# A change to a kernel

A Trainium2 kernel in raw Bass. Each change is traced through the code before it is run; then its result is given, and at the end why.

## The inputs

From the reference program:

~~~python
kernel_name = 'mk_lm_tower_d1_tok_ids512_r4_483175'
~~~

The reference program's inputs, by name, type and shape:

~~~text
x: int32 [2, 1024]
L0_tok_emb_table: float32 [125, 128]
L0_tok_conv_w: float32 [128, 4, 2]
L0_attn_Wq: float32 [512, 128]
L0_attn_Wk: float32 [512, 128]
L0_attn_Wv: float32 [512, 128]
L0_attn_Wo: float32 [128, 512]
L0_ffn_ln_g: float32 [128]
L0_ffn_ln_b: float32 [128]
L0_ffn_attn_w: float32 [128, 128]
L0_ffn_attn_b: float32 [128]
L0_ffn_gate_w: float32 [8, 128]
L0_ffn_fc1_w: float32 [8, 512, 128]
L0_ffn_fc1_b: float32 [8, 512]
L0_ffn_fc2_w: float32 [8, 128, 512]
L0_ffn_fc2_b: float32 [8, 128]
L0_ffn_next_w: float32 [128, 128]
L0_ffn_next_b: float32 [128]
~~~

## The kernel

This version passes the check below. Parts that the changes do not touch are left out, as marked.

~~~python
from contextlib import ExitStack
import concourse.bass as bass
from concourse import mybir
F32 = mybir.dt.float32
F32R = mybir.dt.float32r
I32 = mybir.dt.int32
ALU = mybir.AluOpType
ACT = mybir.ActivationFunctionType
AX = mybir.AxisListType
C = 128
B, S = 2, 1024
HEADS, D = 8, 64
PAIRS = HEADS // 2
STEPS = B * PAIRS
CHUNK = 128
NCH = B * S // CHUNK
KCH = S // CHUNK
GROUP = 4
NG = NCH // GROUP
E, HID = 8, 512
HC = HID // 128
DUOS = B * E // 2
TAPS = 2
EPS = 1e-5
SCALE = float(D) ** -0.5
BANK = 512
SLOTS = 3
UNITS = 2 * KCH
PARTS = KCH
TILES = KCH
CONV_BANK = (0, 1, 6, 7)
MAXES = [(v, qc, keys) for v in range(STEPS) for qc in range(KCH) for keys in range(2)]
AHEAD = 12
ROW_COUNT = 16 * 2 * GROUP
WARM_START = 7
IDS_BANK = (4, 5, 6, 7)
VOCAB_ROWS = 128
EARLY_EXPERTS, LATE_EXPERTS = range(4), range(4, E)
LATE_FEATURES = ("features",)
PROLOGUE = ([("k", 0), ("q", 0)] + [("max", *m) for m in MAXES[:6]] + [LATE_FEATURES]
            + [("max", *m) for m in MAXES[6:AHEAD]])
VALUES_BEHIND = {("q", 0): (0, 1), ("max", *MAXES[2]): (2, 3, 4, 5), ("max", *MAXES[5]): (6, 7),
                 ("max", *MAXES[7]): (8, 9, 10, 11), ("max", *MAXES[10]): (12, 13, 14, 15)}
EXP_TABLE_BEHIND = ("max", *MAXES[6])
FFN_ITEMS = {(STEPS - 1, 0): [("wo",)], (STEPS - 1, 3): [("nt",)], (STEPS - 1, 5): [("xa",)], (STEPS - 1, 6): [("last den", 0)]}
PREFILLED = (2, 4, 6)
UNFILLED = ((0, 2, 0), (STEPS - 1, 4, 0), (STEPS - 1, 4, 1))
def units_of(s, part):
    return [(s, 2 * (part % 4) + i, part // 4) for i in range(2)]
def beside_values(s, part):
    items = []
    if part == 0 and s + 1 < STEPS:
        items += [("k", s + 1), ("q", s + 1)]
    if part == 3 and s > 0:
        items.append(("den", s - 1))
    return items + FFN_ITEMS.get((s, part), [])
def part_items(s, part):
    maxes = [("max", *m) for m in MAXES[AHEAD + 2 * (s * PARTS + part):][:2]]
    items = maxes[:1]
    items += [("exp", *u) for u in units_of(s, part)] + maxes[1:]
    beside = beside_values(s, part)
    items += beside
    if part % 4 < 3:
        items.append(("fill", *units_of(s, part + 1)[0]))
    if s > 0 or part > 0:
        items += [("pv", *u) for u in units_of(*divmod(s * PARTS + part - 1, PARTS))]
    if part == 0 and s > 0:
        items.append(("o", s - 1, 1))
    if part == 4:
        items += [("o", s, 0)] * (s + 1 < STEPS) + [("inv", s - 1)] * (s > 0)
    if s == STEPS - 1 and part in (1, 2, 3):
        items.append(("norms", part))
    return items
def step_items(s):
    items = [item for part in range(PARTS) for item in part_items(s, part)]
    if s == STEPS - 1:
        items += [("join",)] + [("pv", *u) for u in units_of(s, PARTS - 1)] + [("hidden",), ("last den", 1)]
    return items
NO_SLOT = ("join", "hidden", "pv", "o", "inv", "norms", "fill")
def numbered(items, first):
    n = first
    for item in items:
        if item[0] in NO_SLOT:
            yield item, None
        else:
            yield item, n
            n += 1
STEP_ITEMS = [step_items(s) for s in range(STEPS)]
FIRST = [len(PROLOGUE)]
for items_of_step in STEP_ITEMS:
    FIRST.append(FIRST[-1] + len([i for i in items_of_step if i[0] not in NO_SLOT]))
ALL_ITEMS = PROLOGUE + [i for items_of_step in STEP_ITEMS for i in items_of_step if i[0] not in NO_SLOT]
FIRST_SLOT, LATE_SLOT, SUMS_SLOT = ((FIRST[-1] - 3 + i) % SLOTS for i in range(3))
def unit(s, kc, half):
    return s * UNITS + half * KCH + kc
WHOLE_SLOT = ("exp", "max", "k", "q")
FILLED = [item[1:] for n, item in enumerate(ALL_ITEMS)
          if item[0] == "exp" and item[2] in PREFILLED and item[1:] not in UNFILLED and ALL_ITEMS[n - SLOTS][0] in WHOLE_SLOT]
def filled_up_to(turn):
    return len([u for u in FILLED if 2 * u[0] + u[2] <= turn])
def tile_added(s, kc):
    return s // 2 * (KCH - 1) + (kc - 1 if kc > 1 else kc + 1)
def sums_made(s, half):
    return s // 2 * (KCH - 1) + (KCH - 3 if (s, half) == (STEPS - 1, 1) else KCH - 1)
def build(nc, x, tables, w_in, wo_in, small_in, next_b, fc_in, out):
    VOCAB = VOCAB_ROWS
    with ExitStack() as ctx:
        def sem(name):
            return ctx.enter_context(nc.semaphore(name))
        def sb(name, shape, dt=F32, scope=ctx):
            return scope.enter_context(nc.sbuf_tensor(name, shape, dt))
        slots = [ctx.enter_context(nc.psum_tensor(f"slot{i}", [128, 2 * BANK], F32)) for i in range(SLOTS)]
        acc_o = ctx.enter_context(nc.psum_tensor("acc_o", [128, 2 * BANK], F32))
        def bank(k):
            t = slots[k // 2] if k < 2 * SLOTS else acc_o
            return t[:, (k % 2) * BANK:(k % 2 + 1) * BANK]
        ident = sb("ident", [128, 128])
        ones = sb("ones", [128, D])
# ... lines 119 to 139 left out
        with ExitStack() as att:
# ... lines 141 to 146 left out
            def operands(p, scope):
                return [sb(f"{name}{p}", [128, S], F32R, scope) for name in ("q_round", "q_rest", "k_round", "k_rest", "max_rows_of")]
            probs = [sb(f"probs{i}", [128, 2, BANK], F32, att) for i in range(TILES)]
            half_maxes = sb("half_maxes", [128, 2, KCH, 2], F32, att)
            maxes = sb("maxes", [128, 2, KCH], F32R, att)
            max_planes = [sb(f"max_plane{i}", [128, 2 * BANK], F32, att) for i in range(2)]
            minus_rows = sb("minus_rows", [128, CHUNK], F32R, att)
            odd_operands = operands(1, att)
            with ExitStack() as early:
                xR = sb("xR", [C, B * S], F32R, early)
                xL = sb("xL", [C, B * S], F32R, early)
                q_round, q_rest, k_round, k_rest, max_rows_of = zip(operands(0, early), odd_operands)
                wR = sb("wR", [C, 2, PAIRS, 2 * D], F32R, early)
                wL = sb("wL", [C, 2, PAIRS, 2 * D], F32R, early)
# ... lines 161 to 166 left out
        hidT = [wide[i].rearrange("p (e r n) -> p e r n", e=2, r=HC) for i in range(2)]
        yT = [wide[2][:, i * 2 * CHUNK:(i + 1) * 2 * CHUNK] for i in range(2)]
        z_pre = [wide[2][:, (i + 2) * 2 * CHUNK:(i + 3) * 2 * CHUNK].rearrange("p (e c) -> p e c", e=2) for i in range(2)]
        z_act = [wide[3][:, i * 2 * CHUNK:(i + 1) * 2 * CHUNK].rearrange("p (e c) -> p e c", e=2) for i in range(2)]
        out_sb = [wide[3][:, (i + 2) * 2 * CHUNK:(i + 3) * 2 * CHUNK].rearrange("p (e c) -> p e c", e=2) for i in range(2)]
        flat = attn_out[:, :, :].rearrange("p s n -> p (s n)")
        h0 = flat[:, 0:NCH * C].rearrange("p (t c) -> p t c", c=C)
        x1 = flat[:, NCH * C:2 * NCH * C].rearrange("p (t c) -> p t c", c=C)
        PAD = 2 * NCH * C
        onehot = flat[:, PAD:PAD + B * (S + 1)].rearrange("p (b n) -> p b n", b=B)
        ids_rows = residual[0:NG, 0:GROUP, :].rearrange("p t c -> p (t c)")
        ids_whole, row_select = xL[0:NG, 0:BANK], xL[0:NG, BANK:BANK + NG]
        vflat = v_all[:, :, :, :].rearrange("p s k d -> p (s k d)")
# ... lines 180 to 182 left out
        def expert(e):
            return fc_early[:, e] if e in EARLY_EXPERTS else fc_late[:, e - LATE_EXPERTS[0]]
        fc1_b_col = small[:, 2 * C:2 * C + E * HC]
        fc2_b_col = small[:, 2 * C + 32:2 * C + 40]
# ... lines 187 to 206 left out
        maxed = sem("maxed")
        max_joined = sem("max_joined")
        rows_loaded = sem("rows_loaded")
        rows_stored, plane_loaded, filled_in = sem("rows_stored"), sem("plane_loaded"), sem("filled_in")
        summed = [[sem(f"summed_{p}_{half}") for half in ("low", "high")] for p in ("even", "odd")]
        den_copied = sem("den_copied")
# ... lines 213 to 229 left out
        last_out_made = sem("last_out_made")
        def release(item):
            kind = item[0]
            if kind == "exp":
                return exped, unit(*item[1:]) + 1
            if kind in "qk":
                return split, 2 * item[1] + (1 if kind == "k" else 2)
            if kind == "max":
                return maxed, MAXES.index(item[1:]) + 1
            if kind == "features":
                return x_rest, NG
            if kind == "wo":
                return h1_made, 2
            if kind == "nt":
                return normT_made, 1
            if kind == "xa":
                return xa_made, 2
            return (inverted, STEPS + item[1]) if kind == "last den" else (den_copied, item[1] + 1)
        def head_rows(h):
            return slice(h * D, (h + 1) * D)
        last_pair = sums[STEPS % 2][0]
        duo_slots, late_slot = (slots[FIRST_SLOT], slots[SUMS_SLOT]), slots[LATE_SLOT]
        rows_dram = nc.dram_tensor("rows_scratch", [2, 2, BANK], F32, kind="Internal").ap()
        inv_dram = nc.dram_tensor("inv_scratch", [128, 2 * S // 128], F32, kind="Internal").ap()
        out_d = out.rearrange("b (j e p) c -> b j p e c", e=2, p=CHUNK)
        block = ctx.enter_context(nc.Block())
        @block.sync
        def _(sp):
            sp.dma_start(ids_rows.bitcast(I32), x.rearrange("b (g n) -> (b g) n", g=NG // B)).then_inc(ids_loaded, 16)
            sp.wait_ge(w_loaded, 48)
            sp.dma_start(small[:, :], small_in).then_inc(small_loaded, 16)
            sp.dma_start(next_b_row[:, :], next_b.rearrange("(a c) -> a c", a=1).partition_broadcast(128)
                         .rearrange("p a c -> p (a c)")).then_inc(small_loaded, 16)
            sp.dma_start(woT[:, :, :], wo_in).then_inc(wo_loaded, 16)
            def spread(s):
                sp.wait_ge(den_copied, s + 1)
                sp.dma_start(den_flat[:, :], den_sb[0:128:32, :]).then_inc(den_spread, 16)
                sp.wait_ge(inverted, s + 1)
                sp.dma_start(inv_dram[:, :], inv_flat[:, :]).then_inc(inv_stored, 16)
                sp.wait_ge(inv_stored, s * 16 + 16)
                if s > 0:
                    sp.wait_ge(normalised, s)
                for h in range(2):
                    sp.dma_start(inv_sb[h * D:(h + 1) * D, :],
                                 inv_dram[h * 64:(h + 1) * 64, :].rearrange("(a p) n -> a (p n)", a=1)
                                 .partition_broadcast(D).rearrange("p a n -> p (a n)")).then_inc(inv_loaded, 16)
            def max_rows(v, half):
                i = 2 * v + half
                if i > 0:
                    sp.wait_ge(max_joined, GROUP + i)
                if i > 0:
                    sp.wait_ge(rows_loaded, ROW_COUNT * i)
                for c in range(GROUP):
                    qc = half * GROUP + c
                    if i == 0:
                        sp.wait_ge(max_joined, c + 1)
                    for h in range(2):
                        sp.dma_start(max_rows_of[v % 2][h * D:h * D + 1, qc * CHUNK:(qc + 1) * CHUNK].bitcast(F32),
                                     maxes[:, h, qc:qc + 1].bitcast(F32)).then_inc(rows_loaded, 16)
                sp.wait_ge(rows_loaded, ROW_COUNT * (i + 1))
                if i > 1:
                    sp.wait_ge(plane_loaded, 16 * (i - 1))
                sp.dma_start(rows_dram[half], max_rows_of[v % 2][0:128:D, half * BANK:(half + 1) * BANK].bitcast(F32)).then_inc(rows_stored, 16)
                sp.wait_ge(rows_stored, 16 * i + 16)
                if i > 1:
                    sp.wait_ge(filled_in, filled_up_to(i - 2))
                sp.dma_start(max_planes[half][:, :], rows_dram[half:half + 1].rearrange("a h n -> a (h n)").partition_broadcast(128)
                             .rearrange("p a n -> p (a n)")).then_inc(plane_loaded, 16)
            def load_experts(which, loaded):
                for e in which:
                    sp.dma_start(expert(e), fc_in[e]).then_inc(loaded, 16)
            sp.wait_ge(pads_made, 1)
            max_rows(0, 0)
            early, late = list(EARLY_EXPERTS), list(LATE_EXPERTS)
            for s in range(STEPS):
                max_rows(s, 1)
                if s > 0:
                    spread(s - 1)
                if s + 1 < STEPS:
                    max_rows(s + 1, 0)
                if s == PAIRS:
                    sp.wait_ge(pv_done, unit(PAIRS, 0, 0))
                if s in (PAIRS, PAIRS + 1):
                    load_experts(early[s % PAIRS * 2:][:2], fc_loaded[0])
                elif s == STEPS - 2:
                    sp.wait_ge(split, 2 * STEPS)
                    load_experts(late[:2], fc_loaded[1])
            load_experts(late[2:], fc_loaded[1])
            for d in range(DUOS):
                if d < DUOS - 1:
                    sp.wait_ge(out_made, d + 1)
                else:
                    sp.wait_ge(last_out_made, 1)
                sp.dma_start(out_d[d // (DUOS // B), d % (DUOS // B)], out_sb[d % 2]).then_inc(out_stored[d % 2], 16)
            for stored in out_stored:
                sp.wait_ge(stored, 16 * DUOS // 2)
        @block.tensor
        def _(pe):
            def keep_warm(count, to):
                for _ in range(count):
                    pe.matmul(to[:, 0:128], ident[:, :], ident[:, :], start=True, stop=True)
            pe.wait_ge(consts_made, 1)
            keep_warm(WARM_START, bank(2))
            pe.wait_ge(ids_made, 1)
            for g in range(NG):
                pe.matmul(bank(IDS_BANK[g]), row_select[:, g:g + 1].broadcast_to([NG, 128]), ids_whole,
                          start=True, stop=True).then_inc(ids_spread, 1)
            pe.wait_ge(tables_loaded, 16)
            pe.matmul(bank(3)[:, 0:TAPS * C], embT, convT, start=True, stop=True).then_inc(folded_ready, 1)
            def conv(b):
                for g in range(b * NG // B, (b + 1) * NG // B):
                    pe.wait_ge(onehot_made, (g + 2) if b == 0 else NG + 1)
                    for j in range(GROUP):
                        c0 = (g * GROUP + j) * CHUNK - b * S
                        for t in range(TAPS):
                            last = pe.matmul(bank(CONV_BANK[g])[:, j * C:(j + 1) * C], onehot[:, b, c0 + t:c0 + t + CHUNK],
                                             folded[:, t * C:(t + 1) * C], start=(t == 0), stop=(t == TAPS - 1))
                    last.then_inc(conv_filled, 1)
# ... lines 348 to 350 left out
            def x_to_features(g, to):
                for j in range(GROUP):
                    last = pe.transpose(to[:, j * CHUNK:(j + 1) * CHUNK], x1[:, g * GROUP + j, :], ident[:, :])
                return last
            def values(t):
                if t == 0:
                    pe.wait_ge(wv_rest, 1)
                    pe.wait_ge(h0_made, NG)
                elif t == KCH:
                    pe.wait_ge(x_rest, NG)
                if t >= 2:
                    pe.wait_ge(v_sb, t - 1)
                rows = slice(t * CHUNK, (t + 1) * CHUNK)
                for i, (xs, ws) in enumerate(((xR, wvR), (xL, wvR), (xR, wvL))):
                    last = pe.matmul(bank(6 + t % 2), xs[:, rows], ws[:, :], start=(i == 0), stop=(i == 2))
                last.then_inc(v_filled, 1)
            for g in range(NG // B):
                pe.wait_ge(x_normed, GROUP * (g + 1))
                x_to_features(g, bank(CONV_BANK[g])).then_inc(xt_filled, 1)
            def prep_item(item, slot):
# ... lines 371 to 374 left out
                if kind in "qk":
                    w = "qk".index(kind)
                    for half in range(2):
                        if v == 0 and kind == "k":
                            pe.wait_ge(x_rest, half + 1)
                        cols = slice(v // PAIRS * S + half * BANK, v // PAIRS * S + (half + 1) * BANK)
# ... lines 381 to 383 left out
                elif kind == "features":
                    pe.wait_ge(x_late_normed, 1)
                    for g in range(NG // B, NG):
                        last = x_to_features(g, slot[:, g % (NG // B) * BANK:(g % (NG // B) + 1) * BANK])
                else:
                    _, _, qc, half = item
                    if qc == 0 and half == 0:
                        pe.wait_ge(rounded, 2 * v + 2)
                    for h in range(2):
                        last = pe.matmul(slot[:, h * BANK:(h + 1) * BANK],
                                         q_round[p][head_rows(h), qc * CHUNK:(qc + 1) * CHUNK],
                                         k_round[p][head_rows(h), half * BANK:(half + 1) * BANK], start=True, stop=True)
                last.then_inc(filled, 1)
            def wo_half(b, half, slot):
                for j in range(half * GROUP, (half + 1) * GROUP):
                    for r in range(PAIRS):
                        last = pe.matmul(slot[:, j * C:(j + 1) * C], attn_out[:, b * PAIRS + r, j * CHUNK:(j + 1) * CHUNK],
                                         woT[:, r, :], start=(r == 0), stop=(r == PAIRS - 1))
                return last
            def norm_transposed(b, slot):
                pe.wait_ge(n2_made, KCH * (b + 1))
                for j in range(KCH):
                    last = pe.transpose(slot[:, j * CHUNK:(j + 1) * CHUNK], normed2[:, j, :], ident[:, :])
                return last
            def xa_half(b, half, slot):
                cols = slice(half * BANK, (half + 1) * BANK)
                if half == 0:
                    pe.wait_ge(normT_made, b + 1)
                    pe.wait_ge(n1_made, KCH * (b + 1))
                pe.matmul(slot[:, cols], attn_wT, normT[:, cols], start=True, stop=False, skip_group_check=True)
                for j in range(half * GROUP, (half + 1) * GROUP):
                    last = pe.matmul(slot[:, j * CHUNK:(j + 1) * CHUNK], h1n[:, j, :], ident[:, :],
                                     start=False, stop=True, skip_group_check=True)
                return last
            def ffn_item(item, slot):
                kind = item[0]
                if kind == "wo":
                    pe.wait_ge(normalised, PAIRS)
                    pe.wait_ge(wo_loaded, 16)
                    wo_half(0, 0, slot)
                    last = wo_half(0, 1, slot)
                elif kind == "nt":
                    last = norm_transposed(0, slot)
                else:
                    pe.wait_ge(small_loaded, 32)
                    xa_half(0, 0, slot)
                    last = xa_half(0, 1, slot)
                last.then_inc(filled, 1)
            def scores(item, slot):
                _, s, kc, half = item
                p, keys, cols = s % 2, slice(kc * CHUNK, (kc + 1) * CHUNK), slice(half * BANK, (half + 1) * BANK)
                if kc == 0 and half == 0:
                    pe.wait_ge(split, 2 * s + 2)
                terms = [(k_round[p], q_round[p]), (k_round[p], q_rest[p]), (k_rest[p], q_round[p])]
                ahead = item[1:] in FILLED
                if not ahead:
                    terms.append((minus_rows, max_rows_of[p]))
                for i, (ks, qs) in enumerate(terms):
                    if i == 3 and kc == 0:
                        pe.wait_ge(rows_loaded, ROW_COUNT * (2 * s + half + 1))
                    for h in range(2):
                        stationary = ks[head_rows(h), :] if i == 3 else ks[head_rows(h), keys]
                        last = pe.matmul(slot[:, h * BANK:(h + 1) * BANK], stationary, qs[head_rows(h), cols],
                                         start=(i == 0 and not ahead), stop=(i == len(terms) - 1), skip_group_check=ahead)
                last.then_inc(filled, 1)
            def weigh_values(item):
                _, s, kc, half = item
                cols = slice(half * BANK, (half + 1) * BANK)
                pe.wait_ge(exped, unit(s, kc, half) + 1)
                if kc == 0 and s > 0:
                    pe.wait_ge(o_copied, 2 * s - 1 + half)
                for h in range(2):
                    last = pe.matmul(acc_o[head_rows(h), cols], v_all[:, s, kc, head_rows(h)],
                                     probs[unit(s, kc, half) % TILES][:, h, :], start=(kc == 0), stop=(kc == KCH - 1))
                last.then_inc(pv_done, 1)
            def denominators(s, slot):
                for half in range(2):
                    pe.wait_ge(summed[s % 2][half], sums_made(s, half))
                for half in range(2):
                    for h in range(2):
                        quad = 32 * (2 * h + half)
                        last = pe.matmul(slot[quad:quad + 32, 0:BANK], ones[:, 0:32], sums[s % 2][half][:, h, :], start=True, stop=True)
                last.then_inc(filled, 1)
            def last_denominators(half, slot):
                s = STEPS - 1
                parts = [sums[s % 2][half]]
                pe.wait_ge(summed[s % 2][half], sums_made(s, half))
                if half == 1:
                    pe.wait_ge(joined, 1)
                    parts.append(last_pair)
                for h in range(2):
                    for i, part in enumerate(parts):
                        last = pe.matmul(slot[head_rows(h), 0:BANK], ones[:, :], part[:, h, :],
                                         start=(i == 0), stop=(i == len(parts) - 1))
                last.then_inc(filled, 1)
            def hidden(d):
                if d == 0:
                    for loaded, experts in zip(fc_loaded, (EARLY_EXPERTS, LATE_EXPERTS)):
                        pe.wait_ge(loaded, 16 * len(experts))
                    pe.wait_ge(*release(ALL_ITEMS[-3]))
                    pe.wait_ge(xa_made, 2)
                elif d == 1:
                    pe.wait_ge(inverted, STEPS + 1)
                elif d in (DUOS // B, DUOS // B + DUOS // B // 2):
                    pe.wait_ge(xa_made, 2 + 1 + (d > DUOS // B))
                if d >= 2:
                    pe.wait_ge(hid_made, 2 * HC * (d - 1))
                slot = duo_slots[d % 2][:, :].rearrange("p (e r n) -> p e r n", e=2, r=HC)
                for i in range(2):
                    b, e = d // (DUOS // B), d % (DUOS // B) * 2 + i
                    toks = slice(b * S + e * CHUNK, b * S + (e + 1) * CHUNK)
                    for r in range(HC):
                        last = pe.matmul(slot[:, i, r], expert(e)[:, 0, r, :], xaT[:, toks], start=True, stop=True)
                last.then_inc(hid_filled, 1)
            def second(d):
                pe.wait_ge(hid_made, 2 * HC * (d + 1))
                if d >= 2:
                    pe.wait_ge(z_biased, d - 1)
                for i in range(2):
                    e = d % (DUOS // B) * 2 + i
                    o = (d % 2) * BANK + i * CHUNK
                    for r in range(HC):
                        last = pe.matmul(acc_o[:, o:o + CHUNK], expert(e)[:, 1, r, :], hidT[d % 2][:, i, r, :],
                                         start=(r == 0), stop=(r == HC - 1))
                last.then_inc(y_filled, 1)
            def third(d):
                pe.wait_ge(y_made, d + 1)
                for i in range(2):
                    o = (d % 2) * BANK + 2 * CHUNK + i * C
                    last = pe.matmul(acc_o[:, o:o + C], yT[d % 2][:, i * CHUNK:(i + 1) * CHUNK], next_wT,
                                     start=True, stop=True)
                last.then_inc(z_filled, 1)
            for n, item in enumerate(PROLOGUE):
# ... lines 517 to 524 left out
            for s in range(STEPS):
                for item, n in numbered(STEP_ITEMS[s], FIRST[s]):
# ... lines 527 to 532 left out
                    slot = slots[n % SLOTS]
                    if item[0] == "exp" and item[1:] in FILLED:
                        pe.wait_ge(filled_in, FILLED.index(item[1:]) + 1)
                    else:
                        pe.wait_ge(*release(ALL_ITEMS[n - SLOTS]))
                    if item[0] == "exp":
# ... lines 539 to 543 left out
                    elif item[0] in ("wo", "nt", "xa"):
                        ffn_item(item, slot)
                    else:
                        prep_item(item, slot)
            def late_wo(half):
                pe.wait_ge(last_normalised, half + 1)
                wo_half(1, half, late_slot).then_inc(wo_filled, 1)
# ... lines 551 to 573 left out
        def _(act):
# ... lines 575 to 579 left out
            def relu(g):
                act.wait_ge(conv_filled, g + 1)
                act.activation(h0[:, g * GROUP:(g + 1) * GROUP, :],
                               bank(CONV_BANK[g]).rearrange("p (t c) -> p t c", c=C), ACT.Relu).then_inc(h0_made, 1)
            def x_round(g, source):
                act.copy(xR[:, g * BANK:(g + 1) * BANK], source).then_inc(x_rounded, 1)
            def x_sqrt(g):
                own = slice(g * GROUP % KCH, g * GROUP % KCH + GROUP)
                act.wait_ge(x_aggr, GROUP * (g + 1))
                act.activation(std[:, 0, own], mv[:, own, 1], ACT.Sqrt, bias=eps[:, 0:1]).then_inc(x_std, 1)
            act.wait_ge(w_loaded, 48)
# ... lines 591 to 602 left out
            def act_item(item, n):
# ... lines 604 to 618 left out
                elif kind in "qk":
                    act.wait_ge(filled, n + 1)
                    act.copy((q_round if kind == "q" else k_round)[item[1] % 2][:, :], slot[:, :]).then_inc(rounded, 1)
                elif kind == "den":
                    act.wait_ge(filled, n + 1)
# ... lines 624 to 633 left out
            def ln_sqrt(b):
                act.wait_ge(ln_aggr, KCH * (b + 1))
                act.activation(std[:, 0, :], mv[:, :, 1], ACT.Sqrt, bias=eps[:, 0:1]).then_inc(ln_std, 1)
                act.activation(std[:, 1, :], mv[:, :, 1], ACT.Sqrt, scale=1.0 + EPS,
                               bias=eps_squared[:, 0:1]).then_inc(ln_std, 1)
            def early_norms(which, dst, done):
                for j in range(KCH):
                    act.activation(dst[:, j, :], residual[:, j, :], ACT.Identity, bias=shift[:, which, j:j + 1],
                                   scale=rstd[:, which, j:j + 1]).then_inc(done, 1)
            def norm_t(b, slot):
                if b == 0:
                    act.wait_ge(small_loaded, 32)
                act.activation(normT[:, :], slot[:, :], ACT.Identity, bias=b_col, scale=g_col).then_inc(normT_made, 1)
            def xa_copy(b, half, slot):
                act.activation(xaT[:, b * S + half * BANK:b * S + (half + 1) * BANK], slot[:, half * BANK:(half + 1) * BANK],
                               ACT.Identity, bias=attn_b_col).then_inc(xa_made, 1)
            def value_copy(t):
                b, kc = divmod(t, KCH)
                act.wait_ge(v_filled, t + 1)
                act.copy(v_all[:, b * PAIRS:(b + 1) * PAIRS, kc, :],
                         bank(6 + t % 2).rearrange("p (r d) -> p r d", r=PAIRS)).then_inc(v_sb, 1)
            def fill(unit_item):
                _, s, kc, half = unit_item
                n = ALL_ITEMS.index(("exp", s, kc, half))
                act.wait_ge(*release(ALL_ITEMS[n - SLOTS]))
                act.wait_ge(plane_loaded, 16 * (2 * s + half) + 16)
                act.activation(slots[n % SLOTS][:, :], max_planes[half][:, :], ACT.Copy, scale=-1.0).then_inc(filled_in, 1)
            def o_copy(s, half):
                cols = slice(half * BANK, (half + 1) * BANK)
                if s == 0 and half == 0:
                    act.wait_ge(residual_made, NG)
                act.wait_ge(pv_done, unit(s, KCH - 1, half) + 1)
                act.copy(attn_out[:, s, cols], acc_o[:, cols]).then_inc(o_copied, 1)
# ... lines 667 to 675 left out
            for s in range(STEPS):
                for item, n in numbered(STEP_ITEMS[s], FIRST[s]):
                    if item[0] == "fill" and item[1:] in FILLED:
                        fill(item)
                    elif item[0] == "o":
                        o_copy(item[1], item[2])
# ... lines 682 to 690 left out
            def gelu_hidden(d):
                act.wait_ge(hid_filled, d + 1)
                if d >= 2:
                    act.wait_ge(y_filled, d - 1)
                slot = duo_slots[d % 2][:, :].rearrange("p (e r n) -> p e r n", e=2, r=HC)
                for i in range(2):
                    e = d % (DUOS // B) * 2 + i
                    for r in range(HC):
                        act.activation(hidT[d % 2][:, i, r, :], slot[:, i, r], ACT.Gelu,
                                       bias=fc1_b_col[:, e * HC + r:e * HC + r + 1]).then_inc(hid_made, 1)
            def gelu_z(d):
                act.wait_ge(z_biased, d + 1)
                if d >= 2:
                    act.wait_ge(out_made, d - 1)
                act.activation(z_act[d % 2], z_pre[d % 2], ACT.Gelu).then_inc(z_made, 1)
            def late_norm_t():
                act.wait_ge(nt_filled, 1)
                norm_t(1, late_slot)
            def late_xa():
                for half in range(2):
                    act.wait_ge(xa_filled, half + 1)
                    xa_copy(1, half, late_slot)
# ... lines 713 to 728 left out
        def _(dve):
# ... lines 730 to 736 left out
            def make_onehot(g):
                b, first = g // (NG // B), g % (NG // B) * BANK
                dve.wait_ge(ids_spread, g + 1)
                dve.tensor_scalar(onehot[:, b, 1 + first:1 + first + BANK], bank(IDS_BANK[g]), iota_f[:, 0:1], None,
                                  ALU.is_equal).then_inc(onehot_made, 1)
# ... lines 742 to 747 left out
            def x_statistics(g):
                if g == NG // B:
                    dve.wait_ge(x_normed, KCH)
                dve.wait_ge(h0_made, g + 1)
                chunks = range(g * GROUP, (g + 1) * GROUP)
                for t in chunks:
                    dve.bn_stats(stats[:, t % KCH, :], h0[:, t, :]).then_inc(x_stats, 1)
                for t in chunks:
                    dve.wait_ge(x_stats, t + 1)
                    dve.bn_aggr(mv[:, t % KCH, :], stats[:, t % KCH, :]).then_inc(x_aggr, 1)
            def x_inverse(g):
                own = slice(g * GROUP % KCH, g * GROUP % KCH + GROUP)
                dve.wait_ge(x_std, g + 1)
                dve.reciprocal(rstd[:, 0, own], std[:, 0, own]).then_inc(x_rstd, 1)
            def x_normalise(g):
                dve.wait_ge(x_rstd, g + 1)
                for t in range(g * GROUP, (g + 1) * GROUP):
                    dve.tensor_scalar(x1[:, t, :], h0[:, t, :], mv[:, t, 0:1], rstd[:, 0, t:t + 1],
                                      ALU.subtract, ALU.mult).then_inc(x_normed, 1)
            def x_rests(g, source):
                dve.wait_ge(x_rounded, g + 1)
                dve.tensor_tensor(xL[:, g * BANK:(g + 1) * BANK], source,
                                  xR[:, g * BANK:(g + 1) * BANK].bitcast(F32), ALU.subtract).then_inc(x_rest, 1)
            def weight_rests(w):
                dve.wait_ge(weights_sb, 2 - w)
                dve.tensor_tensor(wL[:, w, :, :], raw_w[:, w],
                                  wR[:, w, :, :].bitcast(F32), ALU.subtract).then_inc(w_rest, 1)
            def dve_item(item, n):
                kind, slot = item[0], slots[n % SLOTS]
                if kind == "features":
                    for g in range(NG // B, NG):
                        x_rests(g, slot[:, g % (NG // B) * BANK:(g % (NG // B) + 1) * BANK])
                elif kind in "qk":
                    v = item[1]
                    whole, rest = (q_round, q_rest) if kind == "q" else (k_round, k_rest)
                    dve.wait_ge(rounded, 2 * v + (1 if kind == "k" else 2))
                    dve.tensor_tensor(rest[v % 2][:, :], slot[:, :], whole[v % 2][:, :].bitcast(F32),
                                      ALU.subtract).then_inc(split, 1)
                elif kind == "max":
                    _, v, qc, keys = item
                    dve.wait_ge(filled, n + 1)
                    dve.reduce_max(half_maxes[:, :, qc, keys], slot[:, :].rearrange("p (h n) -> p h n", h=2),
                                   AX.X).then_inc(maxed, 1)
                    own, turn = slice(qc - GROUP + 1, qc + 1), 2 * v + qc // GROUP
                    if turn == 0:
                        own = slice(qc, qc + 1)
                    if keys == 1 and (turn == 0 or qc % GROUP == GROUP - 1):
                        dve.wait_ge(maxed, MAXES.index(item[1:]) + 1)
                        if turn > 1:
                            dve.wait_ge(rows_loaded, ROW_COUNT * (turn - 1))
                        dve.reduce_max(maxes[:, :, own], half_maxes[:, :, own, :], AX.X).then_inc(max_joined, 1)
                elif kind == "wo":
                    dve.wait_ge(filled, n + 1)
                    for half in range(2):
                        add_and_stats(0, half, slot)
                elif kind == "last den":
                    half = item[1]
                    cols = slice(half * BANK, (half + 1) * BANK)
                    dve.wait_ge(filled, n + 1)
                    dve.reciprocal(attn_out[:, STEPS - 1, cols], slot[:, 0:BANK]).then_inc(inverted, 1)
                    dve.wait_ge(inverted, STEPS + half)
                    dve.wait_ge(pv_done, unit(STEPS - 1, KCH - 1, half) + 1)
                    dve.tensor_tensor(attn_out[:, STEPS - 1, cols], acc_o[:, cols], attn_out[:, STEPS - 1, cols],
                                      ALU.mult).then_inc(last_normalised, 1)
            def join_last_pair():
                dve.wait_ge(den_copied, STEPS - 1)
                dve.wait_ge(exped, unit(STEPS - 1, KCH - 1, 1) + 1)
                dve.tensor_tensor(last_pair[:, :, :], probs[KCH - 2][:, :, :], probs[KCH - 1][:, :, :], ALU.add).then_inc(joined, 1)
            def invert(s):
                dve.wait_ge(den_spread, s * 16 + 16)
                dve.reciprocal(inv_flat[:, :], den_flat[:, :]).then_inc(inverted, 1)
            def add_and_stats(b, half, slot):
                own = range(half * GROUP, (half + 1) * GROUP)
                chunks = slice(b * KCH + half * GROUP, b * KCH + (half + 1) * GROUP)
                if b == 0 and half == 0:
                    dve.wait_ge(residual_made, NG)
                if b == 1 and half == 0:
                    dve.wait_ge(n1_made, KCH)
                dve.tensor_tensor(residual[:, chunks, :], slot[:, half * BANK:(half + 1) * BANK]
                                  .rearrange("p (t c) -> p t c", c=C), residual[:, chunks, :], ALU.add).then_inc(h1_made, 1)
                dve.wait_ge(h1_made, 2 * b + half + 1)
                for j in own:
                    dve.bn_stats(stats[:, j, :], residual[:, b * KCH + j, :]).then_inc(ln_stats, 1)
                for j in own:
                    dve.wait_ge(ln_stats, b * KCH + j + 1)
                    dve.bn_aggr(mv[:, j, :], stats[:, j, :]).then_inc(ln_aggr, 1)
            def ln_inverse(b):
                dve.wait_ge(ln_std, 2 * (b + 1))
                dve.reciprocal(rstd[:, :, :], std[:, :, :]).then_inc(ln_rstd, 1)
                dve.wait_ge(ln_rstd, b + 1)
            def ln_shift():
                for which in range(2):
                    dve.scalar_tensor_tensor(shift[:, which, :], mv[:, :, 0], -1.0, rstd[:, which, :],
                                             ALU.mult, ALU.mult).then_inc(shifted, 1)
            def late_norms(which, dst, done):
                for j in range(KCH):
                    dve.tensor_scalar(dst[:, j, :], residual[:, KCH + j, :], mv[:, j, 0:1], rstd[:, which, j:j + 1],
                                      ALU.subtract, ALU.mult).then_inc(done, 1)
            def dve_step(s):
                for item, n in numbered(STEP_ITEMS[s], FIRST[s]):
                    if item[0] == "inv":
                        invert(item[1])
                    elif item[0] == "join":
                        join_last_pair()
                    elif item == ("norms", 1):
                        ln_inverse(0)
                        ln_shift()
                    elif n is not None:
                        dve_item(item, n)
# ... lines 857 to 876 left out
            def y_bias(d):
                e = d % (DUOS // B) * 2
                if d == 0:
                    dve.wait_ge(small_loaded, 32)
                dve.wait_ge(y_filled, d + 1)
                dve.tensor_tensor(yT[d % 2].rearrange("c (e n) -> c e n", e=2),
                                  acc_o[:, (d % 2) * BANK:(d % 2) * BANK + 2 * CHUNK].rearrange("c (e n) -> c e n", e=2),
                                  fc2_b_col[:, e:e + 2].unsqueeze(2).broadcast_to([C, 2, CHUNK]), ALU.add).then_inc(y_made, 1)
            def z_bias(d):
                dve.wait_ge(z_filled, d + 1)
                if d >= 2:
                    dve.wait_ge(z_made, d - 1)
                dve.tensor_tensor(z_pre[d % 2],
                                  acc_o[:, (d % 2) * BANK + 2 * CHUNK:(d % 2 + 1) * BANK].rearrange("p (e c) -> p e c", e=2),
                                  next_b_row[:, :].unsqueeze(1).broadcast_to([128, 2, C]), ALU.add).then_inc(z_biased, 1)
            def late_add_and_stats(half):
                dve.wait_ge(wo_filled, half + 1)
                add_and_stats(1, half, late_slot)
# ... lines 895 to 916 left out
        def _(pool):
# ... lines 918 to 922 left out
            pool.wait_ge(zeroed, 1)
            pool.affine_select(out=ident[:, :], in_=ident[:, :], compare_op=ALU.not_equal, fill=1.0, base=0,
                               pattern=[[-1, 128]], channel_multiplier=1).then_inc(consts_made, 1)
            pool.memset(minus_rows[:, :].bitcast(F32), 0.0).then_inc(zeroed, 1)
# ... lines 927 to 930 left out
            for p in range(2):
                last = pool.memset(max_rows_of[p][:, :].bitcast(F32), 0.0)
            last.then_inc(pads_made, 1)
            late = slice(KCH, 2 * KCH)
# ... lines 935 to 944 left out
            for g in range(NG):
                own = slice(g * GROUP, (g + 1) * GROUP)
                pool.tensor_tensor(residual[:, own, :], h0[:, own, :], x1[:, own, :], ALU.add).then_inc(residual_made, 1)
            def add(s, kc, half):
                even = sums[s % 2][half]
                chain = odd_sum if kc % 2 else even
                own = summed[s % 2][half]
                pool.wait_ge(exped, unit(s, kc, half) + 1)
                if kc == 2 and s > 1:
                    pool.wait_ge(den_copied, s - 1)
                elif kc == 3 and s + half > 0:
                    before = (s, 0) if half else (s - 1, 1)
                    pool.wait_ge(summed[before[0] % 2][before[1]], sums_made(*before))
                elif kc > 3:
                    pool.wait_ge(own, tile_added(s, kc - 2))
                first = probs[kc - 2] if kc < 4 else chain
                pool.tensor_tensor(chain[:, :, :], first[:, :, :], probs[kc][:, :, :], ALU.add).then_inc(own, 1)
            def join_chains(s, half):
                even, own = sums[s % 2][half], summed[s % 2][half]
                pool.wait_ge(own, sums_made(s, half) - 1)
                pool.tensor_tensor(even[:, :, :], even[:, :, :], odd_sum[:, :, :], ALU.add).then_inc(own, 1)
            def normalise(s):
                pool.wait_ge(inv_loaded, s * 32 + 32)
                pool.tensor_tensor(attn_out[:, s, :], attn_out[:, s, :], inv_sb[:, :], ALU.mult).then_inc(normalised, 1)
            for s in range(STEPS):
                for half in range(2):
                    last_half = (s, half) == (STEPS - 1, 1)
                    for kc in range(2, KCH - 2 if last_half else KCH):
                        if half == 1 and s > 0 and kc == (4 if last_half else 6):
                            normalise(s - 1)
                        add(s, kc, half)
# ... lines 976 to 982 left out
_OUT = ((2, 1024, 128), "float32")
def laid_out(inputs):
# ... lines 985 to 1002 left out
    named = {"x": np.asarray(inputs["x"]), "tables": tables, "w": w_in, "wo": wo_in, "small": small_in,
             "next_b": vectors["ffn_next_b"], "fc": fc_in}
    return {name: np.ascontiguousarray(a) for name, a in named.items()}
def kernel(**inputs):
    import numpy as np
# ... lines 1008 to 1011 left out
    for name, a in laid_out(inputs).items():
        arrays[f"in_{name}"] = a
        args.append(nc.dram_tensor(f"in_{name}", a.shape, mybir.dt.from_np(a.dtype), kind="ExternalInput").ap())
    args.append(nc.dram_tensor("out_h", _OUT[0], mybir.dt.from_np(np.dtype(_OUT[1])), kind="ExternalOutput").ap())
    build(nc, *args)
    r = run_bass_kernel_spmd(nc, [arrays], core_ids=[0])
    return r.results[0]["out_h"]
~~~

## The check

Each version is built for the chip and then run in the instruction-level simulator with its race detector on. The run must end, and the outputs must be finite and agree with the reference within bounds. A version can fail by a data race, a semaphore race, a deadlock, NaN or inf, wrong values, a read of memory that it has not written, or a refusal by the build. The simulator fills memory that was never written with NaN and refuses most reads of bytes that still belong to an earlier tile.

## Change 1, to the kernel above

~~~diff
--- before.py
+++ after.py
@@ -31,7 +31,8 @@
 CONV_BANK = (0, 1, 6, 7)
 MAXES = [(v, qc, keys) for v in range(STEPS) for qc in range(KCH) for keys in range(2)]
 AHEAD = 12
-ROW_COUNT = 16 * 2 * GROUP
+def rows_out(turn):
+    return 16 * (GROUP + 2 * turn)
 WARM_START = 7
 IDS_BANK = (4, 5, 6, 7)
 VOCAB_ROWS = 128
@@ -43,8 +44,8 @@
                  ("max", *MAXES[7]): (8, 9, 10, 11), ("max", *MAXES[10]): (12, 13, 14, 15)}
 EXP_TABLE_BEHIND = ("max", *MAXES[6])
 FFN_ITEMS = {(STEPS - 1, 0): [("wo",)], (STEPS - 1, 3): [("nt",)], (STEPS - 1, 5): [("xa",)], (STEPS - 1, 6): [("last den", 0)]}
-PREFILLED = (2, 4, 6)
-UNFILLED = ((0, 2, 0), (STEPS - 1, 4, 0), (STEPS - 1, 4, 1))
+PREFILLED = (0, 2, 4, 6)
+UNFILLED = ((0, 0, 0), (0, 2, 0), (STEPS - 1, 4, 0), (STEPS - 1, 4, 1))
 def units_of(s, part):
     return [(s, 2 * (part % 4) + i, part // 4) for i in range(2)]
 def beside_values(s, part):
@@ -60,8 +61,8 @@
     items += [("exp", *u) for u in units_of(s, part)] + maxes[1:]
     beside = beside_values(s, part)
     items += beside
-    if part % 4 < 3:
-        items.append(("fill", *units_of(s, part + 1)[0]))
+    if (s, part) != (STEPS - 1, PARTS - 1):
+        items.append(("fill", *units_of(*divmod(s * PARTS + part + 1, PARTS))[0]))
     if s > 0 or part > 0:
         items += [("pv", *u) for u in units_of(*divmod(s * PARTS + part - 1, PARTS))]
     if part == 0 and s > 0:
@@ -276,21 +277,21 @@
             def max_rows(v, half):
                 i = 2 * v + half
                 if i > 0:
-                    sp.wait_ge(max_joined, GROUP + i)
-                if i > 0:
-                    sp.wait_ge(rows_loaded, ROW_COUNT * i)
-                for c in range(GROUP):
-                    qc = half * GROUP + c
-                    if i == 0:
-                        sp.wait_ge(max_joined, c + 1)
-                    for h in range(2):
-                        sp.dma_start(max_rows_of[v % 2][h * D:h * D + 1, qc * CHUNK:(qc + 1) * CHUNK].bitcast(F32),
-                                     maxes[:, h, qc:qc + 1].bitcast(F32)).then_inc(rows_loaded, 16)
-                sp.wait_ge(rows_loaded, ROW_COUNT * (i + 1))
+                    sp.wait_ge(rows_loaded, 16 * i)
                 if i > 1:
                     sp.wait_ge(plane_loaded, 16 * (i - 1))
-                sp.dma_start(rows_dram[half], max_rows_of[v % 2][0:128:D, half * BANK:(half + 1) * BANK].bitcast(F32)).then_inc(rows_stored, 16)
-                sp.wait_ge(rows_stored, 16 * i + 16)
+                if i == 0:
+                    for c in range(GROUP):
+                        sp.wait_ge(max_joined, c + 1)
+                        sp.dma_start(rows_dram[half, :, c * CHUNK:(c + 1) * CHUNK].rearrange("h p -> p h"),
+                                     maxes[:, :, c].bitcast(F32), allow_slow_non_contiguous=True).then_inc(rows_stored, 16)
+                else:
+                    sp.wait_ge(max_joined, GROUP + i)
+                    for h in range(2):
+                        sp.dma_start(rows_dram[half, h].rearrange("(c p) -> p c", p=CHUNK),
+                                     maxes[:, h, half * GROUP:(half + 1) * GROUP].bitcast(F32), allow_slow_non_contiguous=True).then_inc(rows_stored, 16)
+                sp.wait_ge(rows_stored, rows_out(i))
+                sp.dma_start(max_rows_of[v % 2][0:128:D, half * BANK:(half + 1) * BANK].bitcast(F32), rows_dram[half]).then_inc(rows_loaded, 16)
                 if i > 1:
                     sp.wait_ge(filled_in, filled_up_to(i - 2))
                 sp.dma_start(max_planes[half][:, :], rows_dram[half:half + 1].rearrange("a h n -> a (h n)").partition_broadcast(128)
@@ -440,7 +441,7 @@
                     terms.append((minus_rows, max_rows_of[p]))
                 for i, (ks, qs) in enumerate(terms):
                     if i == 3 and kc == 0:
-                        pe.wait_ge(rows_loaded, ROW_COUNT * (2 * s + half + 1))
+                        pe.wait_ge(rows_loaded, 16 * (2 * s + half + 1))
                     for h in range(2):
                         stationary = ks[head_rows(h), :] if i == 3 else ks[head_rows(h), keys]
                         last = pe.matmul(slot[:, h * BANK:(h + 1) * BANK], stationary, qs[head_rows(h), cols],
@@ -794,7 +795,7 @@
                     if keys == 1 and (turn == 0 or qc % GROUP == GROUP - 1):
                         dve.wait_ge(maxed, MAXES.index(item[1:]) + 1)
                         if turn > 1:
-                            dve.wait_ge(rows_loaded, ROW_COUNT * (turn - 1))
+                            dve.wait_ge(rows_stored, rows_out(turn - 2))
                         dve.reduce_max(maxes[:, :, own], half_maxes[:, :, own, :], AX.X).then_inc(max_joined, 1)
                 elif kind == "wo":
                     dve.wait_ge(filled, n + 1)
~~~

### Trace

1. The diff, hunk by hunk.
 - `ROW_COUNT` goes. `rows_out(turn)` = 16*(4 + 2*turn) arrives as a count for `rows_stored`.
 - `PREFILLED` gains kc 0 and `UNFILLED` gains (0,0,0). `FILLED`, `filled_in` and the slot banks are touched.
 - `part_items` emits a fill in every part but the last, across half and step borders.
 - `max_rows` now goes `maxes` -> `rows_dram` -> `max_rows_of` and `max_planes`. `rows_loaded` counts 16 per turn, and `rows_stored` counts 64 for turn 0, then 32 per turn.
 - `scores` waits for `rows_loaded` at 16*(2s+half+1), still only when `i == 3 and kc == 0`.
 - DVE guards `maxes` with `rows_stored` instead of `rows_loaded`.

2. Counts. Turn 0 issues four DMAs: 64 = rows_out(0). Turn 1 adds two: 96 = rows_out(1). Turn 15 ends at 16*34 = 544 = 64 + 15*32. `rows_loaded` after turn i is 16*(i+1), and the next turn waits for 16*(i+1) before it issues anything. Only one row load is ever in flight, so that count is unambiguous. The increments of `rows_stored` are held apart by `sp.wait_ge(rows_stored, rows_out(i))`. Both counts close.

3. Shapes. `rows_dram[half, :, c*128:...]` as "h p -> p h" is [128,2] against `maxes[:, :, c]`, [128,2]. `rows_dram[half, h]` as "(c p) -> p c" is [128,4] against [128,4]. `max_rows_of[..][0:128:D, ...]` is [2,512] on partitions 0 and 64, against `rows_dram[half]`, [2,512]. The dtypes are F32 on both sides, with dim 0 carrying the partitions. Single-element runs are slow, and the flag admits them. Each DRAM element is written before it is read: four chunks times two heads in turn 0, two heads times 512 afterwards.

4. Does DVE overwrite `maxes` too early? Turn t writes the half that turn t-2 wrote. It waits for `rows_stored` at rows_out(t-2): 64 for turn 2, 544-64 = 480 = rows_out(13) for turn 15. The only reader of `maxes` is now the store DMA, so this guard is complete.

5. Does the store overwrite `rows_dram[half]` too early? Its readers in turn i-2 are the row load, covered by `rows_loaded` >= 16*i, and the plane load, named by `plane_loaded` >= 16*(i-1). At i = 2 the plane wait is 16 while plane 1 may also be in flight. The later `max_joined` >= 6 follows PE work of turn 1, which comes behind filled units of turn 0 that needed plane 0. That closes the access itself before the store.

6. Does the row load overwrite `max_rows_of[v % 2]` under PE? The store and row load of turn i come behind `max_joined` >= 4+i. For half 0 of v the last max has index 16v+7 = 12+16(v-1)+11, in part 5 of step v-1. PE has then finished step v-2, and matmuls complete in order. For half 1 it lies in part 1 of step v. Closed. The initial memsets are behind `pads_made`.

7. Which kc 0 units become filled?
 - (s,0,0), s >= 1: slotted items before it are exp(s-1,7,1), max, max. `ALL_ITEMS[n-3]` is the exp, in `WHOLE_SLOT`, so it is filled.
 - (0,0,1): before it are exp(0,7,0), max, max. Filled.
 - (s,0,1), s = 1..6: before it are max, den, max; n-3 is the max. Filled.
 - (7,0,1): no maxes remain, so before it are exp(7,7,0), den, nt. Filled.
 Only (0,0,0) keeps the four-term path among the kc 0 units.

8. Can a border fill deadlock? Fill (s+1,0,0) stands in part 7 of step s, after ACT's own exp(s,7,1), which is its release. It needs plane 2s+2, whose maxes end in part 5 of step s, and `spread(s-1)` before it needs the inversion in part 4. Neither depends on that fill. Fill (s,0,1) in part 3 needs plane 2s+1, whose maxes end in part 1, and a release from part 3 that precedes it. No cycle is seen.

9. Is the prefilled bank sound for accumulation? The earlier item covers both whole banks, since `WHOLE_SLOT` excludes den. Per the Trainium skill (PSUM page), ACT writes leave `has_written` bits alone and a matmul without the first flag adds where they are set. Earlier full-width matmuls set them, and `start` is false for filled units. The fill adds the minus-max. Sound. The `filled_in` indices follow the order of `ALL_ITEMS`, and the fills come in the same order.

10. Who now waits for `rows_loaded` on PE? The sole printed wait is under `if i == 3 and kc == 0`. A filled unit has only three terms, because `if not ahead: terms.append((minus_rows, max_rows_of[p]))` leaves the fourth off. For (1,0,0), i takes 0, 1, 2 and the wait is never issued. The next unit (1,1,0) is odd, hence unfilled, and has i = 3, but kc is 1. It reads `max_rows_of[1][head_rows(h), 0:512]` with no wait on `rows_loaded`. The same holds for every turn from 1 to 15.

11. Does another wait imply it? Unit (1,0,0) waits for its `filled_in`, and that fill waits for `plane_loaded` >= 48. SP issues the row load of turn 2, then waits only for `filled_in` of turn 0, then issues plane 2. Between them stands no `wait_ge(rows_loaded, 48)`. That wait opens turn 3, after plane 2 is issued. Thus plane 2 complete proves the DRAM stores complete. The DVE guard is older too: in turn 3 it names the stores of turn 1, which imply only row load 0.

12. Could the shared SP queue order the two loads? The Trainium skill, in DMA: Bandwidth & Descriptors, says completion is not FIFO per issuing engine and that an earlier DMA through the same queue may not have finished its writes. The row load has an outer dim of 2 and the plane load one of 128, so they run on different numbers of engines. Issue order alone does not close it. No wait on `rows_loaded` stands between the write to partitions 0 and 64 and the PE read.

13. Could the old form hide the same gap? There kc 0 was never prefilled, so each half began with a four-term unit that waited. SP also waited for the whole row count before storing and before the plane. Both protections are gone. PE lines 539 to 543 are left out.

14. Weighing. Counts, shapes, the `maxes` guard, the slot releases and the accumulation bits hold. The wait on `rows_loaded` is missing on every turn from 1 on, whatever the timing, and an unordered write and read of `max_rows_of` is what a race detector would report. In time the small row load probably lands first, so wrong values are less likely than the report. The remaining doubt is whether the detector takes one queue's DMAs as ordered. The forecast is a data race on `max_rows_of`, first at (0,1,1).

Verdict before the run: it fails with a data race (chance of passing: 24 in 100).

### Result

The version failed with a semaphore race.

~~~text
SemaphoreRace: The program ends on core 0 but no engine of the core is ordered after these semaphore increments. Wait for each on core 0 before the program ends (a plain Pool drain also waits for Pool's own DMAs):
  semaphore $143 rows_loaded: SP (I-254) (incremented it to 256)
~~~

## Trying a fix

Step 10 found it. The message's `rows_loaded` count of 256 is 16*16, the SP row load of turn 15. Its only waiter would be unit (7,0,1), now filled with three terms. In this patch the first four-term unit of every turn, kc 1 where kc 0 is filled, waits.

~~~diff
--- before.py
+++ after.py
@@ -441,5 +441,5 @@
                     terms.append((minus_rows, max_rows_of[p]))
                 for i, (ks, qs) in enumerate(terms):
-                    if i == 3 and kc == 0:
+                    if i == 3 and kc <= 1:
                         pe.wait_ge(rows_loaded, 16 * (2 * s + half + 1))
                     for h in range(2):
~~~

Unit (s,1,half) is odd, so always unfilled; its fourth term now waits for its turn's row load, and (7,1,1) waits for 256. Unit (0,0,0) keeps its wait. Each row load is issued after the previous count is complete, so the counts are unambiguous. SP issues the row load before the plane that kc 0 already needs, so no new cycle appears. The remaining risk is a wrong value that the end-of-program message hid. Chance of passing: 85 in 100.

The patched version passed the check.

The pass bears out that the last `rows_loaded` increment lacked a waiter. The patch adds the wait in every turn from 1 to 15, so the pass does not tell whether a waiter for the last increment alone would have satisfied the check. The patched version was not run on a chip. The patch cures the fault: (s,1,half) waits before it reads `max_rows_of`. Only (0,1,0) repeats a wait that (0,0,0) has made. The new row path and the filled kc 0 units all stay.

## Why change 1 failed

The message gives the deciding rule: at the end of the program some engine must be ordered after every DMA's semaphore increment. Before change 1 two waits gave that: kc 0 always had its fourth term, and SP waited for `ROW_COUNT * (i + 1)`.

The trace in hindsight. Step 2 went wrong. It found each `rows_loaded` count unambiguous because the next turn waits for 16*(i+1), and ended "Both counts close." It never asked who waits for 16*16. `max_rows(s, 1)` at s = 7 is the last call, so SP's waits stop at 240. Step 14 repeats the error when it lists the counts among what holds.

Steps 7 and 10 had the rest: (7,0,1) is filled, and PE's wait is skipped for turns 1 to 15. Joined with step 2 they give the reported increment exactly.

Steps 10 to 13 name a wait on `rows_loaded` that PE lacks, and the patched version adds it with the same line. The run of change 1 reported the semaphore and no data race. Step 14 forecast the data race first, and that report did not come. The one message does not tell why no data race was named.

To carry over. When a change takes a DMA semaphore's wait off some path, find for every increment, the last one above all, a wait (or, for Pool's own DMAs, a plain Pool drain) that still orders some engine after it, directly or through other waits; a wait at the head of the next turn never covers the final turn.
